# A change to a kernel

A Trainium2 kernel in raw Bass. Each change is traced through the code before it is run; then its result is given, and at the end why.

## The inputs

From the reference program:

~~~python
kernel_name = 'mk_decoder_preln_d1_seqx_r4_36b8fe'
~~~

The reference program's inputs, by name, type and shape:

~~~text
x: float32 [32, 256, 256]
ctx_768: float32 [32, 77, 192]
L0_attn_Wq: float32 [64, 256]
L0_attn_Wk: float32 [64, 256]
L0_attn_Wphi: float32 [64]
L0_attn_Wy_w: float32 [256, 256]
L0_attn_Wy_b: float32 [256]
L0_attn_We_w: float32 [256, 64]
L0_attn_We_b: float32 [256]
L0_xattn_Wq: float32 [256, 256]
L0_xattn_bq: float32 [256]
L0_xattn_Wk: float32 [192, 256]
L0_xattn_bk: float32 [256]
L0_xattn_Wv: float32 [192, 256]
L0_xattn_bv: float32 [256]
L0_xattn_Wo: float32 [256, 256]
L0_xattn_bo: float32 [256]
L0_ffn_Wr: float32 [256, 8]
L0_ffn_br: float32 [8]
L0_ffn_W1: float32 [8, 256, 512]
L0_ffn_b1: float32 [8, 512]
L0_ffn_W2: float32 [8, 512, 256]
L0_ffn_b2: float32 [8, 256]
~~~

## The kernel

This version passes the check below. Parts that the changes do not touch are left out, as marked.

~~~python
import concourse.bass as bass
from concourse import mybir
from contextlib import ExitStack
F32 = mybir.dt.float32
BF16 = mybir.dt.bfloat16
ALU = mybir.AluOpType
ACT = mybir.ActivationFunctionType
AX = mybir.AxisListType
I32 = mybir.dt.int32
B, N, C, A = 32, 256, 256, 64
CD, NK, H, D = 192, 77, 16, 16
E, F = 8, 512
P = 128
UNITS = B * N // P
PAIRS = P // 2
CHUNK = 8
STEPS = PAIRS // CHUNK
GROUPS = 4
SIDE = PAIRS // GROUPS
# ... lines 20 to 25 stand in the diff
AT_ID, AT_WEIGHT, AT_MEAN, AT_SCALE = range(C, C + 4)
ROUTE = 16 + B * N // P + TILES + 1
NO_ROW = 2.0 * B * N
EPS_RHO, EPS_DEN, EPS_LN = 1e-8, 1e-9, 1e-5
ON_POOL, ON_ACT = (2, 6), (1, 4, 7)
ON_DVE = tuple(p for p in range(CHUNK) if p not in ON_POOL + ON_ACT)
def wait(eng, sem, n):
    if isinstance(n, int) and n <= 0:
        return
    eng.wait_ge(sem, n)
def is_unit(n):
    return not isinstance(n, int) or 0 <= n < UNITS
def is_tile(t):
    return not isinstance(t, int) or 0 <= t < TILES
def is_batch(n):
    return not isinstance(n, int) or 0 <= n < B
def decoder(nc, x, ctxT, wq, wk, wphi, wy, wy_b, we, we_b, xwq, xbq, xwk, xbk, xwv, xbv, xwo, xbo,
# ... lines 43 to 46 left out
    with ExitStack() as ctx:
        def sb(name, shape, dt=F32):
            return ctx.enter_context(nc.sbuf_tensor(name, shape, dt))
# ... lines 50 to 57 stand in the diff
        eps_ln = sb("eps_ln", [P, 1])
        phi = sb("phi", [P, 1])
        selw = sb("selw", [P, SIDE, 32])
        selb = sb("selb", [3 * 32, SIDE, P], BF16)
        wq_s = sb("wq_s", [P, KC, P])
        wk_s = sb("wk_s", [P, KC, P])
        wy_s = sb("wy_s", [P, KC, C])
        we_s = sb("we_s", [P, C + 1])
        vbias = sb("vbias", [P, C])
        minus_rho = sb("minus_rho", [A, P])
        xin = sb("xin", [P, 2, C])
        xnT = sb("xnT", [P, KC, N])
# ... lines 70 to 73 left out
        k2 = sb("k2", [P, 2, N])
        q2 = sb("q2", [P, 2, 2, GROUPS, SIDE])
        vy = sb("vy", [P, 2, 2, C + 1])
        nmax = sb("nmax", [P, 1])
        ex = sb("ex", [P, N])
        rem = sb("rem", [P, N])
        parts = sb("parts", [P, 3, N], BF16)
        g3 = sb("g3", [3 * 32, 2, GROUPS, N], BF16)
        exT = sb("exT", [P, 2, P])
        ew = sb("ew", [P, 2, GROUPS, SIDE])
        ew2 = sb("ew2", [P, GROUPS, 2, SIDE])
        xres = sb("xres", [P, 2, C])
        den = sb("den", [P, 1])
        rden = sb("rden", [P, 1])
        x1 = sb("x1", [P, C])
        xwq_s = sb("xwq_s", [P, KC, C])
        xwk_s = sb("xwk_s", [CC, 2, C])
        xwv_s = sb("xwv_s", [CC, 2, C])
        xwo_s = sb("xwo_s", [P, KC, C])
        xbq_s = sb("xbq_s", [P, KC])
        xbk_s = sb("xbk_s", [P, KC])
# ... lines 95 to 97 left out
        cT = sb("cT", [CC, 2, NK])
        kT = sb("kT", [P, KC, NK])
        kbd = sb("kbd", [P, KC, H // 2, NK])
        vx = sb("vx", [NK, H, D + 1])
# ... lines 102 to 105 left out
        xn2 = sb("xn2", [P, C])
        xn2T = sb("xn2T", [P, KC, P])
        qT = sb("qT", [P, KC, P])
        hmax = sb("hmax", [P, H])
        pr = sb("pr", [P, H, NK])
        pT = sb("pT", [NK, H, P])
        hden = sb("hden", [P, H])
        att = sb("att", [P, H, D])
        attT = sb("attT", [P, KC, P])
        x1b = sb("x1b", [P, C])
        pay = sb("pay", [P, 2, ROW])
        st3 = sb("st3", [P, 6])
        sd3 = sb("sd3", [P, 1])
        xn3 = sb("xn3", [P, C])
        xn3T = sb("xn3T", [P, KC, P])
        wr_s = sb("wr_s", [P, KC, E])
        br_s = sb("br_s", [P, E])
        tri = sb("tri", [P, 2, P])
# ... lines 124 to 127 left out
        lg = sb("lg", [P, E])
# ... lines 129 to 131 left out
        oh = sb("oh", [P, E])
        base = sb("base", [P, E])
        rank = sb("rank", [P, E])
# ... lines 135 to 139 left out
        s_setup = sem("setup_vector")
        s_vb_ps = sem("vbias_psum")
        s_x_in = sem("x_loaded")
        s_ctx_in = sem("context_loaded")
# ... lines 144 to 154 left out
        s_k = sem("k_ready")
        s_vy_ps = sem("vy_in_psum")
        s_vy = sem("vy_ready")
        s_relu_dve = sem("relu_vector")
        s_relu_act = sem("relu_scalar")
        s_relu_pool = sem("relu_pool")
        s_sqrt = sem("sqrt_done")
        s_scores = sem("scores_ready")
        s_nmax = sem("negmax_ready")
        s_ex = sem("exp_ready")
# ... lines 165 to 170 left out
        s_summed = sem("pairs_summed")
        s_exT_ps = sem("exT_in_psum")
        s_exT = sem("exT_ready")
        s_ew2 = sem("ew2_ready")
        s_o_ps = sem("o_in_psum")
        s_den = sem("den_ready")
        s_rden = sem("rden_ready")
        s_x1 = sem("x1_ready")
# ... lines 179 to 182 left out
        s_xn2 = sem("ln2_rows")
        s_xn2T_ps = sem("xn2T_in_psum")
        s_xn2T = sem("xn2T_ready")
        s_qT_ps = sem("qT_in_psum")
        s_qT = sem("qT_ready")
        s_kv_ps = sem("kv_in_psum")
        s_kT = sem("kT_ready")
        s_vx = sem("vx_ready")
        s_kbd = sem("kbd_ready")
        s_xs_ps = sem("xscores_in_psum")
        s_hmax = sem("head_max_ready")
        s_sub = sem("xscores_shifted")
        s_pr = sem("probs_ready")
        s_pT_ps = sem("pT_in_psum")
        s_pT = sem("pT_ready")
        s_pv_ps = sem("pv_in_psum")
        s_hden = sem("head_den_ready")
        s_att = sem("att_ready")
        s_attT_ps = sem("attT_in_psum")
        s_attT = sem("attT_ready")
        s_x1b = sem("x1_with_bias")
        s_y_ps = sem("xattn_out_in_psum")
        s_x2 = sem("x2_ready")
# ... lines 206 to 210 left out
        s_xn3T_ps = sem("xn3T_in_psum")
        s_xn3T = sem("xn3T_ready")
        s_lg_ps = sem("logits_in_psum")
        s_lg = sem("logits_ready")
# ... lines 215 to 218 left out
        s_oh = sem("onehot_ready")
        s_rank_ps = sem("rank_in_psum")
        s_rank = sem("rank_ready")
        s_base = sem("base_moved")
# ... lines 223 to 229 left out
        stage = e[:].rearrange("p u j q n -> p (u j q n)")
# ... lines 231 to 479 left out
        def _(sp):
            for dst, src in consts:
                sp.dma_start(dst, src).then_inc(s_const, 16)
            def slot(v, b, c):
# ... lines 484 to 500 left out
                if odd and is_batch(b):
                    wait(sp, s_kv_ps, b)
                    take_waits(sp)
                    sp.dma_start(cT[:], ctxT[:, bass.ds(b, 1), :, :]).then_inc(s_ctx_in, 16)
# ... lines 505 to 508 left out
            return e[:, v_par, j, p, :]
# ... lines 510 to 519 stand in the diff
                wait(eng, s_q, 2 * (b + 1))
            wait(eng, s_summed, 32 * (v - 2) + 4 * j + 4)
        @block.gpsimd
        def _(pool):
            pool.wait_ge(s_const, 16 * len(consts))
# ... lines 525 to 531 stand in the diff
                        for p in ON_POOL:
                            op = nc.gpsimd.tensor_scalar(
                                pair_ap(cc % 2, j, p), k2[:, cc // 2, :], query(cc // 2, cc % 2, j, p), 0.0,
                                ALU.add, ALU.max)
                        op.then_inc(s_relu_pool, 1)
# ... lines 537 to 565 left out
        def _(act):
            act.wait_ge(s_const, 16 * len(consts))
            act.wait_ge(s_setup, SETUP)
# ... lines 569 to 582 stand in the diff
                            op = nc.scalar.activation(pair_ap(cc % 2, j, p), k2[:, cc // 2, :], ACT.Relu,
                                                      bias=query(cc // 2, cc % 2, j, p))
                        op.then_inc(s_relu_act, 1)
# ... lines 586 to 589 left out
                    if step == 6 and is_unit(v - 3):
                        act.wait_ge(s_mv3, v - 2)
                        wait(act, s_rs3, v - 3)
                        nc.scalar.activation(sd3[:], pay[:, 1 - c % 2, AT_SCALE:AT_SCALE + 1], ACT.Sqrt,
                                             bias=eps_ln[:]).then_inc(s_sd3, 1)
            def background(v, b, c, step):
                odd, last, pb = c % 2, (c + 1) % 2, c // 2
                nb = (pb + odd) % 2
                if step == 0:
                    if odd and is_batch(b + 1):
                        act.wait_ge(s_mv1, 2 * (b + 2))
                        wait(act, s_rs1, b + 1)
                        nc.scalar.activation(sd1[:], mv1[:, :, 1], ACT.Sqrt, bias=eps_ln[:]).then_inc(s_sd1, 1)
                    if is_unit(v - 1):
# ... lines 604 to 610 stand in the diff
                        nc.scalar.activation(els[:], lg[:], ACT.Exp, accum_out=sume[:]).then_inc(s_els, 1)
                    if is_unit(v - 3):
                        act.wait_ge(s_sub, 4 * (v - 2))
                        nc.scalar.activation(pr[:], pr[:], ACT.Exp, scale=D ** -0.5).then_inc(s_pr, 1)
# ... lines 615 to 629 stand in the diff
                        nc.scalar.activation(pT[:, 4 * g:4 * g + 4, :],
                                             bk[0:NK, :].rearrange("p (h q) -> p h q", h=4), ACT.Copy
# ... lines 632 to 660 stand in the diff
        @block.tensor
# ... lines 662 to 859 stand in the diff
            moe_matmuls(pe)
        @block.vector
        def _(dve):
            nc.vector.memset(eps_rho[:], EPS_RHO).then_inc(s_setup, 1)
            nc.vector.memset(eps_ln[:], EPS_LN).then_inc(s_setup, 1)
# ... lines 865 to 867 left out
            nc.vector.memset(we_s[:, C:C + 1], 0.0).then_inc(s_setup, 1)
            nc.vector.memset(ew2[:], 0.0).then_inc(s_setup, 1)
            dve.wait_ge(s_const, 16 * len(consts))
            nc.vector.tensor_scalar(selw[:].rearrange("p s m -> p (s m)"), stage[:, 0:512], phi[:], None, ALU.mult
                                    ).then_inc(s_setup, 1)
# ... lines 873 to 879 stand in the diff
            def ln1_stats(b):
# ... lines 881 to 889 left out
            def weigh(n, par, j, p):
                s, g = 2 * j + p // 4, p % 4
                if p % 2 == 0:
# ... lines 893 to 899 stand in the diff
            def slot(v, b, c):
# ... lines 901 to 907 stand in the diff
                        wait(dve, s_ew2, 2 * (n - 1))
                    for p in range(CHUNK):
                        if is_unit(n):
                            weigh(n, par, j, p)
                        if is_unit(vv) and p in ON_DVE:
# ... lines 913 to 925 left out
            def softmax(v, b, c, step, p):
                odd, last, pb = c % 2, (c + 1) % 2, c // 2
                nb = (pb + 1) % 2
                n = v - 1
                if is_unit(n):
# ... lines 931 to 937 stand in the diff
                        wait(dve, s_g3, 192 * n)
                        nc.vector.tensor_copy(parts[:, 0, :], ex[:]).then_inc(s_hi, 1)
                    if step == 0 and p == 7:
                        dve.wait_ge(s_hi, v)
                        nc.vector.tensor_tensor(rem[:], ex[:], parts[:, 0, :], ALU.subtract).then_inc(s_r1, 1)
# ... lines 943 to 949 left out
                if odd and is_batch(b + 1):
# ... lines 951 to 958 left out
                    if step == 2 and p == 7:
                        dve.wait_ge(s_q_ps, b + 2)
                        wait(dve, s_relu_act, 8 * (v - 1))
                        wait(dve, s_relu_pool, 8 * (v - 1))
                        wait(dve, s_relu_dve, 8 * (v - 1))
                        for i in range(2):
# ... lines 965 to 971 stand in the diff
                    wait(dve, s_o_ps, v - 2)
                    for i in range(2):
                        half = slice(A * i, A * i + A)
                        nc.vector.tensor_copy(ew2[half, :, i, :], ew[half, odd, :, :]).then_inc(s_ew2, 1)
            def residual(v, b, c, step, p):
                odd, pb = c % 2, c // 2
                nb = (pb + 1) % 2
                n = v - 2
                if is_unit(n):
# ... lines 981 to 987 stand in the diff
                        nc.vector.reciprocal(rden[:], den[:]).then_inc(s_rden, 1)
                    if step == 4 and p == 2:
                        dve.wait_ge(s_rden, n + 1)
# ... lines 991 to 997 stand in the diff
                        wait(dve, s_mv2, n)
                        nc.vector.bn_stats(st2[:], x1[:]).then_inc(s_st2, 1)
# ... lines 1000 to 1006 left out
                    if step == 5 and p == 1:
                        dve.wait_ge(s_rs2, n + 1)
# ... lines 1009 to 1022 stand in the diff
                n, z, w = v - 3, v - 4, v - 5
                if is_unit(n):
                    row = pay[:, 1 - odd, :]
                    if step == 6 and p == 3:
                        dve.wait_ge(s_x2, n + 1)
# ... lines 1028 to 1036 left out
                    if step == 7 and p == 4:
                        dve.wait_ge(s_rs3, n + 1)
                        wait(dve, s_xn3T_ps, n)
                        nc.vector.tensor_scalar(xn3[:], row[:, 0:C], row[:, AT_MEAN:AT_MEAN + 1],
# ... lines 1041 to 1050 stand in the diff
                        nc.vector.tensor_reduce(nlmax[:], lg[:], AX.X, ALU.max, negate=True).then_inc(s_lmax, 1)
                    if step == 4 and p == 6:
                        dve.wait_ge(s_lmax, z + 1)
                        nc.vector.tensor_scalar(lg[:], lg[:], nlmax[:], None, ALU.add).then_inc(s_lsub, 1)
# ... lines 1055 to 1062 left out
                    if step == 5 and p == 4:
                        dve.wait_ge(s_kmax, z + 1)
                        wait(dve, s_pos, z)
                        wait(dve, s_rank_ps, z)
                        nc.vector.tensor_scalar(oh[:], key[:], kmax[:], None, ALU.is_equal).then_inc(s_oh, 1)
# ... lines 1068 to 1077 stand in the diff
                                                       op0=ALU.mult, op1=ALU.add, accum_out=pos[:]
# ... lines 1079 to 1087 left out
            def cross(v, b, c, step, p):
                odd, pb = c % 2, c // 2
                nb = (pb + 1) % 2
                n, late = v - 2, v - 3
# ... lines 1092 to 1120 stand in the diff
                    nc.vector.tensor_reduce(hmax[:, 4 * g:4 * g + 4], bk, AX.X, ALU.max).then_inc(s_hmax, 1)
                    dve.wait_ge(s_hmax, 4 * n + g + 1)
                    nc.vector.tensor_tensor(pr[:, 4 * g:4 * g + 4, :], bk,
                                            hmax[:, 4 * g:4 * g + 4].unsqueeze(2).to_broadcast([P, 4, NK]),
                                            ALU.subtract).then_inc(s_sub, 1)
# ... lines 1126 to 1141 left out
    half = np.arange(P) // A
    selw = (m[None, None, :] == 16 * half[:, None, None] + s[None, :, None]).astype(np.float32)
    k = np.arange(96) % 32
    selb = (k[:, None, None] == 16 * half[None, None, :] + s[None, :, None]).astype(np.float32)
# ... lines 1146 to 1177 left out
~~~

## The check

Each version is built for the chip and then run in the instruction-level simulator with its race detector on. The run must end, and the outputs must be finite and agree with the reference within bounds. A version can fail by a data race, a semaphore race, a deadlock, NaN or inf, wrong values, a read of memory that it has not written, or a refusal by the build. The simulator fills memory that was never written with NaN and refuses most reads of bytes that still belong to an earlier tile. The race detector takes semaphore waits and drains, with what follows from them, as order. Queue order serves between TensorE's matmuls and transposes, except in the row-tile case below; on another engine it does not order a compute instruction's write after an earlier compute instruction's read, whatever the distance. It also counts as data races, when nothing orders them, two engines on one PSUM bank and 32-partition quadrant, reads included; two matmuls from different row tiles of one tiling mode into one bank and quadrant; and two Pool instructions in which different Q7 cores both read or both write the same 16 partitions, the cores being counted from each operand's start partition. A wait on an engine's compute instruction covers its earlier compute instructions. Most reads of SBUF or PSUM bytes last written under another tensor's name are refused, padding included.

## Change 1, to the kernel above

~~~diff
--- before.py
+++ after.py
@@ -20,6 +20,7 @@
 KC = C // P
 CC = CD // 2
 LAG = 2
+RELU_AHEAD, SQRT_AHEAD = 2, 1
 REGION = B * N + P
 TILES = B * N // P + E
 ROW = C + 4
@@ -50,8 +51,12 @@
         def sem(name):
             return ctx.enter_context(nc.semaphore(name))
         bank = [ctx.enter_context(nc.psum_tensor(f"bank{i}", [P, 512], F32)) for i in range(8)]
-        score_bank, weight_bank = bank[0:2], bank[2:4]
-        xa, xb, sa, sb_ = bank[4], bank[5], bank[6], bank[7]
+        score_bank = [bank[0][:, N * i:N * i + N] for i in range(2)]
+        weight_bank = bank[1:5]
+        work0, work1, work2 = bank[5], bank[6], bank[7]
+        out_ps, rank_ps, logit_ps = work1[:, E:E + C + 1], work0[:, 0:2 * E], work1[:, 0:E]
+        exT_ps, xn2T_ps, y_ps = work2[:, N:2 * N], work0[:, C:2 * C], work1[:, C:2 * C]
+        k_ctx_ps, v_ctx_ps = work2[:, C:C + KC * NK], work2[0:NK, 0:C]
         e = sb("e", [P, 2, STEPS, CHUNK, N])
         ident = sb("ident", [P, P])
         eps_rho = sb("eps_rho", [P, 1])
@@ -510,10 +515,10 @@
         def query(b_par, u, j, p):
             s = 2 * j + p // GROUPS
             return q2[:, b_par, u, p % GROUPS, s:s + 1]
-        def ahead(v, b, c, step):
-            if step + 1 < STEPS:
-                return v, b, c, step + 1
-            return v + 1, (b + c % 2), (c + 1) % 4, 0
+        def ahead(v, b, c, step, by):
+            if step + by < STEPS:
+                return v, b, c, step + by
+            return v + 1, (b + c % 2), (c + 1) % 4, step + by - STEPS
         def wait_relu(eng, v, b, j):
             if j == 0:
                 wait(eng, s_k, b + 1)
@@ -525,7 +530,7 @@
             pool.wait_ge(s_setup, SETUP)
             def slot(v, b, c):
                 for step in range(STEPS):
-                    vv, bb, cc, j = ahead(v, b, c, step)
+                    vv, bb, cc, j = ahead(v, b, c, step, RELU_AHEAD)
                     if is_unit(vv):
                         wait_relu(pool, vv, bb, j)
                         take_waits(pool)
@@ -569,14 +574,15 @@
             def slot(v, b, c):
                 odd, last, pb = c % 2, (c + 1) % 2, c // 2
                 for step in range(STEPS):
-                    if is_unit(v):
-                        wait(act, s_relu_dve, 8 * v + step + 1)
-                        wait(act, s_relu_pool, 8 * v + step + 1)
-                        wait(act, s_relu_act, 8 * v + step + 1)
-                        ej = e[:, odd, step, :, :]
+                    vs, _, cs, js = ahead(v, b, c, step, SQRT_AHEAD)
+                    if is_unit(vs):
+                        wait(act, s_relu_dve, 8 * vs + js + 1)
+                        wait(act, s_relu_pool, 8 * vs + js + 1)
+                        wait(act, s_relu_act, 8 * vs + js + 1)
+                        ej = e[:, cs % 2, js, :, :]
                         nc.scalar.activation(ej, ej, ACT.Sqrt, bias=eps_rho[:]).then_inc(s_sqrt, 1)
                     background(v, b, c, step)
-                    vv, bb, cc, j = ahead(v, b, c, step)
+                    vv, bb, cc, j = ahead(v, b, c, step, RELU_AHEAD)
                     if is_unit(vv):
                         wait_relu(act, vv, bb, j)
                         for p in ON_ACT:
@@ -604,7 +610,7 @@
                         act.wait_ge(s_nmax, v)
                         wait(act, s_exT_ps, v - 1)
                         wait(act, s_split, v - 1)
-                        nc.scalar.activation(ex[:], score_bank[last][:, 0:N], ACT.Exp, bias=nmax[:]).then_inc(s_ex, 1)
+                        nc.scalar.activation(ex[:], score_bank[last], ACT.Exp, bias=nmax[:]).then_inc(s_ex, 1)
                     if is_unit(v - 5):
                         act.wait_ge(s_lsub, v - 4)
                         wait(act, s_wt, v - 5)
@@ -615,15 +621,15 @@
                 if step == 1 and odd and is_batch(b + 1):
                     act.wait_ge(s_xnT_ps, b + 2)
                     wait(act, s_vy_ps, b + 1)
-                    nc.scalar.activation(xnT[:], sa[:, :].rearrange("p (k n) -> p k n", k=KC), ACT.Copy
+                    nc.scalar.activation(xnT[:], work2[:, :].rearrange("p (k n) -> p k n", k=KC), ACT.Copy
                                          ).then_inc(s_xnT, 1)
                 if step == 1 and is_unit(v - 4):
                     act.wait_ge(s_xn3T_ps, v - 3)
                     wait(act, s_lg_ps, v - 4)
-                    nc.scalar.activation(xn3T[:], sb_[:, 0:C].rearrange("p (k n) -> p k n", k=KC), ACT.Copy
+                    nc.scalar.activation(xn3T[:], work2[:, 0:C].rearrange("p (k n) -> p k n", k=KC), ACT.Copy
                                          ).then_inc(s_xn3T, 1)
                 if step in (1, 2) and is_unit(v - 3):
-                    for i, bk in ((0, xa), (1, xb)):
+                    for i, bk in ((0, work0), (1, work1)):
                         g = 2 * (step - 1) + i
                         act.wait_ge(s_pT_ps, 4 * (v - 3) + g + 1)
                         wait(act, s_pv_ps, v - 3)
@@ -632,29 +638,29 @@
                                              ).then_inc(s_pT, 1)
                 if step == 3 and odd and is_batch(b + 1):
                     act.wait_ge(s_k_ps, b + 2)
-                    nc.scalar.activation(k2[:, nb, :], sa[:, 0:N], ACT.Copy).then_inc(s_k, 1)
+                    nc.scalar.activation(k2[:, nb, :], work2[:, 0:N], ACT.Copy).then_inc(s_k, 1)
                 if step == 4:
                     if is_unit(v - 3):
                         act.wait_ge(s_attT_ps, v - 2)
                         wait(act, s_y_ps, v - 3)
-                        nc.scalar.activation(attT[:], xb[:, 0:C].rearrange("p (k n) -> p k n", k=KC), ACT.Copy
+                        nc.scalar.activation(attT[:], work0[:, 0:C].rearrange("p (k n) -> p k n", k=KC), ACT.Copy
                                              ).then_inc(s_attT, 1)
                 if step == 5:
                     if is_unit(v - 1):
                         act.wait_ge(s_exT_ps, v)
                         wait(act, s_o_ps, v - 1)
-                        nc.scalar.activation(exT[:], sa[:, 0:N].rearrange("p (k n) -> p k n", k=2), ACT.Copy
+                        nc.scalar.activation(exT[:], exT_ps.rearrange("p (k n) -> p k n", k=2), ACT.Copy
                                              ).then_inc(s_exT, 1)
                     if is_unit(v - 2):
                         act.wait_ge(s_xn2T_ps, v - 1)
                         wait(act, s_qT_ps, v - 2)
-                        nc.scalar.activation(xn2T[:], xa[:, 0:C].rearrange("p (k n) -> p k n", k=KC), ACT.Copy
+                        nc.scalar.activation(xn2T[:], xn2T_ps.rearrange("p (k n) -> p k n", k=KC), ACT.Copy
                                              ).then_inc(s_xn2T, 1)
                 if step == 6 and is_unit(v - 2):
                     act.wait_ge(s_qT_ps, v - 1)
                     wait(act, s_xs_ps, 4 * (v - 2))
                     for k in range(KC):
-                        nc.scalar.activation(qT[:, k, :], xb[:, k * P:(k + 1) * P], ACT.Identity,
+                        nc.scalar.activation(qT[:, k, :], work1[:, k * P:(k + 1) * P], ACT.Identity,
                                              bias=xbq_s[:, k:k + 1]).then_inc(s_qT, 1)
             slots(act, slot)
             moe_gelu(act)
@@ -662,198 +668,207 @@
         def _(pe):
             pe.wait_ge(s_const, 16 * len(consts))
             pe.wait_ge(s_setup, SETUP - 2)
-            nc.tensor.matmul(xa[:, 0:C], minus_rho[:], we_s[0:A, 0:C], start=True, stop=True).then_inc(s_vb_ps, 1)
+            nc.tensor.matmul(work0[:, 0:C], minus_rho[:], we_s[0:A, 0:C], start=True, stop=True).then_inc(s_vb_ps, 1)
             pe.wait_ge(s_setup, SETUP)
             def scores(v, c, step, first):
                 for p in range(first, first + GROUPS):
                     g, s = p % GROUPS, 2 * step + p // GROUPS
-                    op = nc.tensor.matmul(score_bank[c % 2][32 * g:32 * g + 32, 0:N], selw[:, s, :],
+                    op = nc.tensor.matmul(score_bank[c % 2][32 * g:32 * g + 32, :], selw[:, s, :],
                                           e[:, c % 2, step, p, :], start=(s == 0), stop=(s == SIDE - 1),
                                           tile_position=(0, 32 * g))
                 if step == STEPS - 1 and first:
                     op.then_inc(s_scores, 1)
             def spread(n, par, j, m):
                 s, g = 2 * j + m // 2, 2 * (m % 2)
-                wait(pe, s_summed, 32 * n + 4 * j + m - 1)
-                nc.tensor.matmul(weight_bank[m % 2][:, :], selb[:, s, :], g3[:, par, g:g + 2, :],
+                wait(pe, s_summed, 32 * n + 4 * j + m - 3)
+                nc.tensor.matmul(weight_bank[m][:, :], selb[:, s, :], g3[:, par, g:g + 2, :],
                                  start=True, stop=True).then_inc(s_wb, 1)
             def slot(v, b, c):
                 odd, last = c % 2, (c + 1) % 2
                 for step in range(STEPS):
                     n, par, j = (v - 1, last, step - LAG) if step >= LAG else (v - 2, odd, step + STEPS - LAG)
-                    if is_unit(v):
-                        pe.wait_ge(s_sqrt, 8 * v + step + 1)
-                        if step == 0:
-                            wait(pe, s_ex, v - 1)
                     if is_unit(n) and j == 0:
                         pe.wait_ge(s_g3, 192 * (n + 1))
                     for m in range(4):
                         if is_unit(n):
                             spread(n, par, j, m)
-                        if is_unit(v) and m % 2 == 0:
+                        if is_unit(v) and step == 0 and m == 3:
+                            pe.wait_ge(s_sqrt, 8 * v + 1)
+                            wait(pe, s_ex, v)
+                            scores(v, c, step, 0)
+                            scores(v, c, step, GROUPS)
+                        if is_unit(v) and step > 0 and m % 2 == 0:
+                            if m == 0:
+                                pe.wait_ge(s_sqrt, 8 * v + step + 1)
                             scores(v, c, step, 2 * m)
-                        if m == 1:
-                            cross(v, b, c, step)
+                        cross(v, b, c, step, m)
                         if m == 3:
                             self_attention(v, b, c, step)
             def self_attention(v, b, c, step):
                 odd, last, pb = c % 2, (c + 1) % 2, c // 2
-                nb = (pb + odd) % 2
                 if odd and is_batch(b + 1):
                     if step == 1:
                         pe.wait_ge(s_xn1, 2 * (b + 2))
                         wait(pe, s_exT, v - 1)
+                        wait(pe, s_vy, b + 1)
+                        wait(pe, s_sub, 4 * (v - 2))
+                        wait(pe, s_xn3T, v - 3)
                         for r in range(2):
                             for k in range(KC):
-                                op = nc.tensor.transpose(sa[:, k * N + r * P:k * N + r * P + P],
+                                op = nc.tensor.transpose(work2[:, k * N + r * P:k * N + r * P + P],
                                                          xin[:, r, k * P:(k + 1) * P], ident[:])
                         op.then_inc(s_xnT_ps, 1)
                     if step == 2:
                         pe.wait_ge(s_xnT, b + 2)
                         for k in range(KC):
-                            op = nc.tensor.matmul(sa[:, 0:N], wq_s[:, k, :], xnT[:, k, :],
+                            op = nc.tensor.matmul(work2[:, 0:N], wq_s[:, k, :], xnT[:, k, :],
                                                   start=(k == 0), stop=(k == KC - 1))
                         op.then_inc(s_q_ps, 1)
                     if step == 3:
                         pe.wait_ge(s_q, 2 * (b + 2))
                         for k in range(KC):
-                            op = nc.tensor.matmul(sa[:, 0:N], wk_s[:, k, :], xnT[:, k, :],
+                            op = nc.tensor.matmul(work2[:, 0:N], wk_s[:, k, :], xnT[:, k, :],
                                                   start=(k == 0), stop=(k == KC - 1))
                         op.then_inc(s_k_ps, 1)
                     if step == 5:
+                        pe.wait_ge(s_k, b + 2)
                         if is_unit(v - 1):
                             pe.wait_ge(s_exT, v)
-                        else:
-                            pe.wait_ge(s_k, b + 2)
                         for r in range(2):
                             for k in range(KC):
-                                op = nc.tensor.matmul(sa[:, r * C:(r + 1) * C], xnT[:, k, r * P:(r + 1) * P],
+                                op = nc.tensor.matmul(work2[:, r * C:(r + 1) * C], xnT[:, k, r * P:(r + 1) * P],
                                                       wy_s[:, k, :], start=(k == 0), stop=(k == KC - 1))
                         op.then_inc(s_vy_ps, 1)
                 if step == 0 and is_unit(v - 4):
                     pe.wait_ge(s_xn3, v - 3)
-                    wait(pe, s_sub, 4 * (v - 2) if is_unit(v - 3) else 4 * (v - 3))
+                    if is_unit(v - 3):
+                        pe.wait_ge(s_sub, 4 * (v - 3) + 2)
                     for k in range(KC):
-                        op = nc.tensor.transpose(sb_[:, k * P:(k + 1) * P], xn3[:, k * P:(k + 1) * P], ident[:])
+                        op = nc.tensor.transpose(work2[:, k * P:(k + 1) * P], xn3[:, k * P:(k + 1) * P], ident[:])
                     op.then_inc(s_xn3T_ps, 1)
+                if step == 2 and not odd and is_batch(b - 1):
+                    pe.wait_ge(s_ctx_in, 16 * b)
+                    pe.wait_ge(s_exT, v - 1)
+                    wait(pe, s_xn3T, v - 3)
+                    if is_batch(b):
+                        pe.wait_ge(s_vy, b + 1)
+                    for k in range(KC):
+                        for h in range(2):
+                            nc.tensor.matmul(k_ctx_ps[:, k * NK:(k + 1) * NK], xwk_s[:, h, k * P:(k + 1) * P],
+                                             cT[:, h, :], start=(h == 0), stop=(h == 1))
+                    for h in range(2):
+                        op = nc.tensor.matmul(v_ctx_ps, cT[:, h, :], xwv_s[:, h, :],
+                                              start=(h == 0), stop=(h == 1))
+                    op.then_inc(s_kv_ps, 1)
                 if step == 3 and is_unit(v - 2):
                     pe.wait_ge(s_ew2, 2 * (v - 1))
                     pe.wait_ge(s_exT, v - 1)
                     pe.wait_ge(s_vy, b)
-                    wait(pe, s_x1, v - 2)
-                    wait(pe, s_xn3T, v - 3)
                     vb = (pb + 1) % 2
                     for r in range(2):
-                        nc.tensor.matmul(sb_[:, 0:C + 1], exT[:, r, :], vy[:, vb, r, :],
+                        nc.tensor.matmul(out_ps, exT[:, r, :], vy[:, vb, r, :],
                                          start=(r == 0), stop=False)
-                    nc.tensor.matmul(sb_[:, 0:C + 1], ew2[:].rearrange("p g i s -> p (g i s)"), we_s[:],
+                    nc.tensor.matmul(out_ps, ew2[:].rearrange("p g i s -> p (g i s)"), we_s[:],
                                      start=False, stop=True).then_inc(s_o_ps, 1)
-                if step == 4:
-                    if is_unit(v - 1):
-                        pe.wait_ge(s_ex, v)
-                        if odd and is_batch(b + 1):
-                            pe.wait_ge(s_k, b + 2)
-                        if not odd and is_batch(b):
+                if step == 4 and is_unit(v - 1):
+                    pe.wait_ge(s_ex, v)
+                    if odd and is_batch(b + 1):
+                        pe.wait_ge(s_k, b + 2)
+                    if not odd:
+                        if is_batch(b - 1):
+                            pe.wait_ge(s_kT, 2 * b)
+                            pe.wait_ge(s_vx, b)
+                        if is_batch(b):
                             pe.wait_ge(s_vy, b + 1)
-                        for r in range(2):
-                            op = nc.tensor.transpose(sa[:, r * P:(r + 1) * P], ex[:, r * P:(r + 1) * P], ident[:])
-                        op.then_inc(s_exT_ps, 1)
-                    if not odd and is_batch(b - 1):
-                        pe.wait_ge(s_ctx_in, 16 * b)
-                        pe.wait_ge(s_x1, v - 1)
-                        for k in range(KC):
-                            for h in range(2):
-                                nc.tensor.matmul(sb_[:, k * NK:(k + 1) * NK], xwk_s[:, h, k * P:(k + 1) * P],
-                                                 cT[:, h, :], start=(h == 0), stop=(h == 1))
-                        for h in range(2):
-                            op = nc.tensor.matmul(sb_[0:NK, C:2 * C], cT[:, h, :], xwv_s[:, h, :],
-                                                  start=(h == 0), stop=(h == 1))
-                        op.then_inc(s_kv_ps, 1)
+                    for r in range(2):
+                        op = nc.tensor.transpose(exT_ps[:, r * P:(r + 1) * P], ex[:, r * P:(r + 1) * P], ident[:])
+                    op.then_inc(s_exT_ps, 1)
             def head_scores(n, g, bk):
                 k, h = g // 2, 4 * (g % 2)
                 nc.tensor.matmul(bk[:, 0:4 * NK], qT[:, k, :], kbd[:, k, h:h + 4, :], start=True, stop=True
                                  ).then_inc(s_xs_ps, 1)
-            def cross(v, b, c, step):
+            def cross(v, b, c, step, m):
                 n, late = v - 2, v - 3
                 if step == 7 and is_unit(n):
-                    pe.wait_ge(s_qT, 2 * (n + 1))
-                    pe.wait_ge(s_kbd, b)
-                    wait(pe, s_x2, n)
-                    head_scores(n, 0, xa)
-                    head_scores(n, 1, xb)
-                    if is_unit(v - 4):
-                        pe.wait_ge(s_base, v - 3)
-                        pe.wait_ge(s_rank, v - 3)
-                    wait(pe, s_exT, n + 2 if is_unit(n + 1) else n + 1)
-                    if c % 2 == 1 and is_batch(b + 1):
-                        pe.wait_ge(s_vy, b + 2)
-                    pe.wait_ge(s_x1, n + 1)
-                    if c % 2 == 0:
-                        pe.wait_ge(s_vx, b)
-                    head_scores(n, 2, sa)
-                    head_scores(n, 3, sb_)
-                if step in (1, 2) and is_unit(late):
+                    if m == 1:
+                        pe.wait_ge(s_qT, 2 * (n + 1))
+                        pe.wait_ge(s_kbd, b)
+                        wait(pe, s_x2, n)
+                        head_scores(n, 0, work1)
+                        wait(pe, s_exT, n + 2 if is_unit(n + 1) else n + 1)
+                        if c % 2 == 1 and is_batch(b + 1):
+                            pe.wait_ge(s_vy, b + 2)
+                        head_scores(n, 1, work2)
+                    if m == 2:
+                        if is_unit(v - 4):
+                            pe.wait_ge(s_base, v - 3)
+                            pe.wait_ge(s_rank, v - 3)
+                        head_scores(n, 2, work0)
+                    if m == 3:
+                        pe.wait_ge(s_sub, 4 * n + 1)
+                        head_scores(n, 3, work1)
+                if step in (1, 2) and m in (1, 2) and is_unit(late):
+                    i = m - 1
+                    g = 2 * (step - 1) + i
+                    bk = (work0, work1)[i]
                     pe.wait_ge(s_pr, late + 1)
-                    for i, bk in ((0, xa), (1, xb)):
-                        g = 2 * (step - 1) + i
-                        if step == 1:
-                            pe.wait_ge(s_sub, 4 * (late + 1))
-                        else:
-                            pe.wait_ge(s_pT, 4 * late + g - 1)
-                        for h in range(4):
-                            op = nc.tensor.transpose(bk[0:NK, h * P:(h + 1) * P], pr[:, 4 * g + h, :], ident[:])
-                        op.then_inc(s_pT_ps, 1)
-                if step == 3 and is_unit(late):
-                    pe.wait_ge(s_pT, 4 * (late + 1))
-                    pe.wait_ge(s_vx, b if c % 2 else b - 1)
-                    for h in range(H):
-                        op = nc.tensor.matmul(xa[:, h * (D + 1):(h + 1) * (D + 1)], pT[:, h, :], vx[:, h, :],
+                    if step == 2:
+                        pe.wait_ge(s_pT, 4 * late + g - 1)
+                    for h in range(4):
+                        op = nc.tensor.transpose(bk[0:NK, h * P:(h + 1) * P], pr[:, 4 * g + h, :], ident[:])
+                    op.then_inc(s_pT_ps, 1)
+                if step == 3 and m in (0, 1) and is_unit(late):
+                    if m == 0:
+                        pe.wait_ge(s_pT, 4 * (late + 1))
+                        pe.wait_ge(s_vx, b if c % 2 else b - 1)
+                    for h in range(m * H // 2, (m + 1) * H // 2):
+                        op = nc.tensor.matmul(work0[:, h * (D + 1):(h + 1) * (D + 1)], pT[:, h, :], vx[:, h, :],
                                               start=True, stop=True)
-                    op.then_inc(s_pv_ps, 1)
-                if step == 3 and is_unit(v - 4):
+                    if m == 1:
+                        op.then_inc(s_pv_ps, 1)
+                if step == 3 and m == 2 and is_unit(v - 4):
                     pe.wait_ge(s_xn3T, v - 3)
                     for k in range(KC):
-                        op = nc.tensor.matmul(xb[:, 0:E], xn3T[:, k, :], wr_s[:, k, :],
+                        op = nc.tensor.matmul(logit_ps, xn3T[:, k, :], wr_s[:, k, :],
                                               start=(k == 0), stop=(k == KC - 1))
                     op.then_inc(s_lg_ps, 1)
-                if step == 6 and is_unit(v - 4):
-                    pe.wait_ge(s_oh, v - 3)
-                    if is_unit(v - 2):
-                        pe.wait_ge(s_x1, v - 1)
-                    if c % 2 == 0 and is_batch(b - 1):
-                        pe.wait_ge(s_kT, 2 * b)
-                        pe.wait_ge(s_vx, b)
-                    for i in range(2):
-                        op = nc.tensor.matmul(sb_[:, E * i:E * i + E], tri[:, i, :], oh[:], start=True, stop=True)
-                    op.then_inc(s_rank_ps, 1)
-                if step == 4 and is_unit(late):
+                if step == 4 and m == 1 and is_unit(late):
                     pe.wait_ge(s_att, late + 1)
-                    wait(pe, s_lg, v - 3)
                     for k in range(KC):
-                        op = nc.tensor.transpose(xb[:, k * P:(k + 1) * P],
+                        op = nc.tensor.transpose(work0[:, k * P:(k + 1) * P],
                                                  att[:].rearrange("p h d -> p (h d)")[:, k * P:(k + 1) * P], ident[:])
                     op.then_inc(s_attT_ps, 1)
-                if step == 5:
-                    if is_unit(n):
-                        pe.wait_ge(s_xn2, n + 1)
-                        if is_unit(late):
-                            pe.wait_ge(s_att, late + 1)
-                        for k in range(KC):
-                            op = nc.tensor.transpose(xa[:, k * P:(k + 1) * P], xn2[:, k * P:(k + 1) * P], ident[:])
-                        op.then_inc(s_xn2T_ps, 1)
+                if step == 5 and m == 1 and is_unit(n):
+                    pe.wait_ge(s_xn2, n + 1)
                     if is_unit(late):
                         pe.wait_ge(s_attT, late + 1)
-                        for k in range(KC):
-                            op = nc.tensor.matmul(xb[:, C:2 * C], attT[:, k, :], xwo_s[:, k, :],
-                                                  start=(k == 0), stop=(k == KC - 1))
-                        op.then_inc(s_y_ps, 1)
-                if step == 6 and is_unit(n):
+                    for k in range(KC):
+                        op = nc.tensor.transpose(xn2T_ps[:, k * P:(k + 1) * P], xn2[:, k * P:(k + 1) * P], ident[:])
+                    op.then_inc(s_xn2T_ps, 1)
+                if step == 5 and m == 2 and is_unit(late):
+                    pe.wait_ge(s_attT, late + 1)
+                    if is_unit(n):
+                        pe.wait_ge(s_x1, n + 1)
+                    if is_unit(v - 4):
+                        pe.wait_ge(s_lg, v - 3)
+                    for k in range(KC):
+                        op = nc.tensor.matmul(y_ps, attT[:, k, :], xwo_s[:, k, :],
+                                              start=(k == 0), stop=(k == KC - 1))
+                    op.then_inc(s_y_ps, 1)
+                if step == 6 and m == 2 and is_unit(v - 4):
+                    pe.wait_ge(s_oh, v - 3)
+                    for i in range(2):
+                        op = nc.tensor.matmul(rank_ps[:, E * i:E * i + E], tri[:, i, :], oh[:], start=True, stop=True)
+                    op.then_inc(s_rank_ps, 1)
+                if step == 6 and m == 1 and is_unit(n):
                     pe.wait_ge(s_xn2T, n + 1)
                     if is_unit(late):
                         pe.wait_ge(s_x2, late + 1)
-                    for m in range(2):
+                    elif is_unit(v - 4):
+                        pe.wait_ge(s_lg, v - 3)
+                    for i in range(2):
                         for k in range(KC):
-                            op = nc.tensor.matmul(xb[:, m * P:(m + 1) * P], xwq_s[:, k, m * P:(m + 1) * P],
+                            op = nc.tensor.matmul(work1[:, i * P:(i + 1) * P], xwq_s[:, k, i * P:(i + 1) * P],
                                                   xn2T[:, k, :], start=(k == 0), stop=(k == KC - 1))
                     op.then_inc(s_qT_ps, 1)
             slots(pe, slot)
@@ -873,7 +888,7 @@
             nc.vector.tensor_copy(selb[:].rearrange("p s m -> p (s m)"), stage[0:96, 512:2560]).then_inc(s_setup, 1)
             nc.vector.tensor_copy(base[:], base0).then_inc(s_setup, 1)
             dve.wait_ge(s_vb_ps, 1)
-            nc.vector.tensor_tensor(vbias[:], xa[:, 0:C], stage[:, 2560:2816], ALU.add).then_inc(s_setup, 1)
+            nc.vector.tensor_tensor(vbias[:], work0[:, 0:C], stage[:, 2560:2816], ALU.add).then_inc(s_setup, 1)
             dve.wait_ge(s_setup, SETUP - 1)
             nc.vector.tensor_tensor(vbias[:], vbias[:], stage[:, 2816:3072], ALU.add).then_inc(s_setup, 1)
             dve.wait_ge(s_setup, SETUP)
@@ -893,7 +908,7 @@
                     dve.wait_ge(s_wb, 32 * n + 4 * j + p // 2 + 1)
                 ep = pair_ap(par, j, p)
                 op = nc.vector.tensor_tensor_reduce(
-                    out=ep, in0=ep, in1=weight_bank[p // 2 % 2][:, (p % 2) * N:(p % 2) * N + N], scale=1.0,
+                    out=ep, in0=ep, in1=weight_bank[p // 2][:, (p % 2) * N:(p % 2) * N + N], scale=1.0,
                     scalar=0.0, op0=ALU.mult, op1=ALU.add, accum_out=ew[:, par, g, s:s + 1])
                 if p % 2 == 1:
                     op.then_inc(s_summed, 1)
@@ -901,7 +916,7 @@
                 odd, last = c % 2, (c + 1) % 2
                 for step in range(STEPS):
                     n, par, j = (v - 1, last, step - LAG) if step >= LAG else (v - 2, odd, step + STEPS - LAG)
-                    vv, bb, cc, jj = ahead(v, b, c, step)
+                    vv, bb, cc, jj = ahead(v, b, c, step, RELU_AHEAD)
                     if is_unit(vv):
                         wait_relu(dve, vv, bb, jj)
                     if is_unit(n) and j == 0:
@@ -931,7 +946,7 @@
                     if step == 0 and p == 0:
                         dve.wait_ge(s_scores, v)
                         wait(dve, s_ex, n)
-                        nc.vector.tensor_reduce(nmax[:], score_bank[last][:, 0:N], AX.X, ALU.max, negate=True
+                        nc.vector.tensor_reduce(nmax[:], score_bank[last], AX.X, ALU.max, negate=True
                                                 ).then_inc(s_nmax, 1)
                     if step == 0 and p == 6:
                         dve.wait_ge(s_ex, v)
@@ -965,7 +980,7 @@
                             half = slice(A * i, A * i + A)
                             nc.vector.tensor_copy(
                                 q2[half, nb, :, :, :].rearrange("p u g s -> p (u g) s"),
-                                sa[half, 0:N].rearrange("p (w i s) -> p w i s", i=2, s=SIDE)[:, :, i, :]
+                                work2[half, 0:N].rearrange("p (w i s) -> p w i s", i=2, s=SIDE)[:, :, i, :]
                             ).then_inc(s_q, 1)
                 if step == 2 and p == 2 and is_unit(v - 2):
                     dve.wait_ge(s_summed, 32 * (v - 1))
@@ -981,7 +996,7 @@
                     if step == 4 and p == 0:
                         dve.wait_ge(s_o_ps, n + 1)
                         wait(dve, s_rden, n)
-                        nc.vector.tensor_scalar(den[:], sb_[:, C:C + 1], EPS_DEN, None, ALU.add).then_inc(s_den, 1)
+                        nc.vector.tensor_scalar(den[:], out_ps[:, C:C + 1], EPS_DEN, None, ALU.add).then_inc(s_den, 1)
                     if step == 4 and p == 1:
                         dve.wait_ge(s_den, n + 1)
                         wait(dve, s_x1, n)
@@ -991,7 +1006,7 @@
                         dve.wait_ge(s_res_in, 16 * (n + 1))
                         wait(dve, s_x1b, n)
                         wait(dve, s_xn2, n)
-                        nc.vector.scalar_tensor_tensor(x1[:], sb_[:, 0:C], rden[:], xres[:, odd, :],
+                        nc.vector.scalar_tensor_tensor(x1[:], out_ps[:, 0:C], rden[:], xres[:, odd, :],
                                                        ALU.mult, ALU.add).then_inc(s_x1, 1)
                     if step == 4 and p == 3:
                         dve.wait_ge(s_x1, n + 1)
@@ -1009,14 +1024,16 @@
                         wait(dve, s_xn2T_ps, n)
                         nc.vector.tensor_scalar(xn2[:], x1[:], mv2[:, 0:1], rs2[:], ALU.subtract, ALU.mult
                                                 ).then_inc(s_xn2, 1)
-                if step == 4 and p == 7 and not odd and is_batch(b - 1):
+                if step == 3 and p == 4 and not odd and is_batch(b - 1):
                     dve.wait_ge(s_kv_ps, b)
                     wait(dve, s_kbd, b - 1)
+                    for k in range(KC):
+                        nc.vector.tensor_scalar(kT[:, k, :], k_ctx_ps[:, k * NK:(k + 1) * NK], xbk_s[:, k:k + 1],
+                                                None, ALU.add).then_inc(s_kT, 1)
+                if step == 3 and p == 7 and not odd and is_batch(b - 1):
                     wait(dve, s_pv_ps, v - 2)
-                    for k in range(KC):
-                        nc.vector.tensor_scalar(kT[:, k, :], sb_[:, k * NK:(k + 1) * NK], xbk_s[:, k:k + 1], None,
-                                                ALU.add).then_inc(s_kT, 1)
-                    nc.vector.tensor_tensor(vx[:, :, 0:D], sb_[0:NK, C:2 * C].rearrange("p (h d) -> p h d", h=H),
+                    dve.wait_ge(s_kv_ps, b)
+                    nc.vector.tensor_tensor(vx[:, :, 0:D], v_ctx_ps.rearrange("p (h d) -> p h d", h=H),
                                             xbv_s[:].rearrange("p (h d) -> p h d", h=H), ALU.add).then_inc(s_vx, 1)
             def routing(v, b, c, step, p):
                 odd = c % 2
@@ -1041,10 +1058,12 @@
                                                 row[:, AT_SCALE:AT_SCALE + 1], ALU.subtract, ALU.mult
                                                 ).then_inc(s_xn3, 1)
                 if is_unit(z):
-                    if step == 3 and p == 7:
+                    if step == 4 and p == 4:
                         dve.wait_ge(s_lg_ps, z + 1)
+                        if is_unit(v - 2):
+                            dve.wait_ge(s_o_ps, v - 1)
                         wait(dve, s_els, z)
-                        nc.vector.tensor_tensor(lg[:], xb[:, 0:E], br_s[:], ALU.add).then_inc(s_lg, 1)
+                        nc.vector.tensor_tensor(lg[:], logit_ps, br_s[:], ALU.add).then_inc(s_lg, 1)
                     if step == 4 and p == 5:
                         dve.wait_ge(s_lg, z + 1)
                         wait(dve, s_lsub, z)
@@ -1068,10 +1087,10 @@
                     if step == 6 and p == 6:
                         dve.wait_ge(s_rank_ps, z + 1)
                         wait(dve, s_base, z)
-                        nc.vector.tensor_tensor(rank[:], sb_[:, 0:E], base[:], ALU.add).then_inc(s_rank, 1)
+                        nc.vector.tensor_tensor(rank[:], rank_ps[:, 0:E], base[:], ALU.add).then_inc(s_rank, 1)
                     if step == 6 and p == 7:
                         dve.wait_ge(s_rank, z + 1)
-                        nc.vector.tensor_tensor(base[:], sb_[:, E:2 * E], base[:], ALU.add).then_inc(s_base, 1)
+                        nc.vector.tensor_tensor(base[:], rank_ps[:, E:2 * E], base[:], ALU.add).then_inc(s_base, 1)
                     if step == 7 and p == 7:
                         wait(dve, s_posi, z)
                         nc.vector.tensor_tensor_reduce(out=rank[:], in0=oh[:], in1=rank[:], scale=1.0, scalar=0.0,
@@ -1092,29 +1111,29 @@
                 if step == 6 and p == 1 and odd and is_batch(b + 1):
                     dve.wait_ge(s_vy_ps, b + 2)
                     wait(dve, s_o_ps, v - 1)
-                    nc.vector.tensor_tensor(vy[:, nb, :, 0:C], sa[:, :].rearrange("p (r c) -> p r c", r=2),
+                    nc.vector.tensor_tensor(vy[:, nb, :, 0:C], work2[:, :].rearrange("p (r c) -> p r c", r=2),
                                             vbias[:].unsqueeze(1).to_broadcast([P, 2, C]), ALU.add).then_inc(s_vy, 1)
                 if is_unit(late):
                     if step == 3 and p == 5:
                         dve.wait_ge(s_pv_ps, late + 1)
                         wait(dve, s_att, late)
-                        pv = xa[:, 0:H * (D + 1)].rearrange("p (h d) -> p h d", h=H)
+                        pv = work0[:, 0:H * (D + 1)].rearrange("p (h d) -> p h d", h=H)
                         nc.vector.reciprocal(hden[:], pv[:, :, D]).then_inc(s_hden, 1)
                     if step == 3 and p == 6:
                         dve.wait_ge(s_hden, late + 1)
                         wait(dve, s_attT_ps, late)
-                        pv = xa[:, 0:H * (D + 1)].rearrange("p (h d) -> p h d", h=H)
+                        pv = work0[:, 0:H * (D + 1)].rearrange("p (h d) -> p h d", h=H)
                         nc.vector.tensor_tensor(att[:], pv[:, :, 0:D], hden[:].unsqueeze(2).to_broadcast([P, H, D]),
                                                 ALU.mult).then_inc(s_att, 1)
                     if step == 5 and p == 6:
                         dve.wait_ge(s_y_ps, late + 1)
                         dve.wait_ge(s_x1b, late + 1)
                         wait(dve, s_scat, 16 * (late - 1))
-                        nc.vector.tensor_tensor(pay[:, 1 - odd, 0:C], xb[:, C:2 * C], x1b[:], ALU.add
+                        nc.vector.tensor_tensor(pay[:, 1 - odd, 0:C], y_ps, x1b[:], ALU.add
                                                 ).then_inc(s_x2, 1)
                 if step == 7 and is_unit(n) and p in (2, 3, 5, 6):
                     g = (2, 3, 5, 6).index(p)
-                    bk = (xa, xb, sa, sb_)[g][:, 0:4 * NK].rearrange("p (h k) -> p h k", h=4)
+                    bk = (work1, work2, work0, work1)[g][:, 0:4 * NK].rearrange("p (h k) -> p h k", h=4)
                     dve.wait_ge(s_xs_ps, 4 * n + g + 1)
                     wait(dve, s_sub, 4 * n)
                     wait(dve, s_pT_ps, 4 * n)
~~~

### Trace

1. Hunks in order.
- Constants: `RELU_AHEAD, SQRT_AHEAD = 2, 1`.
- Banks: both score tiles become halves of bank 0. The weights take banks 1-4, and `work0/1/2` are banks 5/6/7 with named column views.
- `ahead` gains `by`. Pool, ACT and DVE relu use 2, and ACT sqrt uses 1.
- ACT reads are renamed: exp from bank 0; xnT, xn3T, k and exT from work2; pT from work0/work1; attT and xn2T from work0; qT from work1.
- PE: the `spread` wait becomes `m - 3`, and step 0 scores move behind m==3 with `s_ex` v. xnT transposes gain waits on `s_vy`, `s_sub` and `s_xn3T`. kv moves to step 2, and `cross` is split over m with new banks and waits.
- DVE: `work0` for vbias, `weight_bank[p // 2]`, kT/vx at step 3, lg at step 4 p 4 behind `s_o_ps`, rank from work0, and head scores in work1, work2, work0, work1.

2. Score bank. Can PE write bank 0 while its other half is being read? Unit v's first score waits `wait(pe, s_ex, v)`, which the exp of unit v-1 supplies. That exp follows `act.wait_ge(s_nmax, v)`, so both reads of the other half are finished. `start=(s == 0)` clears bits in a bank whose other group has ended. The exp's inputs are `s_scores` v, from slot v-1 step 7, and the DVE maximum at step 0 p 0. The latter needs only the weights from m=0, issued before m=3. This closes without a cycle.

3. Weight banks. Pair m of chunk j raises `s_summed` to 32n+4j+m+1. Bank m was last read by pair m of chunk j-1, at 32n+4(j-1)+m+1 = 32n+4j+m-3, which is exactly the new wait. Closed.

4. Relu two steps ahead. Slot v step 6 writes chunk 0 of v+1 over chunk 0 of v-1, which was weighed at slot v step 2. `wait(eng, s_summed, 32 * (v - 2) + 4 * j + 4)` asks for that. Slot v step 5 writes chunk 7 of v, and chunk 7 of v-2 was weighed at step 1. ACT's sqrt of (v, 1) at slot v step 0 needs `s_relu_act` 8v+2, raised by ACT in slot v-1 step 7. For the first unit, chunks 0 and 1 are made in slot -1 at steps 6 and 7, after q and k of batch 0 at steps 2 and 3. Closed.

5. work0 (bank 5). pT at steps 1 and 2 follows `s_pr` and `s_pT`, and pv waits for all four `s_pT`. attT waits `s_att`, xn2T waits `s_attT`, and rank follows the `s_xn2T` wait at m=1. Head 2 waits `s_base` and `s_rank`. At v=2 xn2T is the first user after the vbias read, which the SETUP wait covers. Closed for the early slots.

6. work1 (bank 6). Head 0 is read by DVE, and head 3 waits `pe.wait_ge(s_sub, 4 * n + 1)`. Logits (0:8) and out (8:265) share the bank, and DVE's lg read waits `s_o_ps` v-1. y (256:512) overlaps out's end and waits `s_x1` n+1 and `s_lg`. qT waits `s_x2`. Ordered.

7. work2 (bank 7), early slots.
- Slot -1: xnT, q, k and vy are chained by `s_xnT`, `s_q` and `s_k`.
- Slot 1: xnT waits `s_vy` 1. exT waits `s_k`, and vy waits `s_exT`.
- Slot 2: kv (v 0:256, k 256:410) waits `s_exT` 1 and `s_vy` 2. exT at step 4 waits `s_kT` 2 and `s_vx` 1. Head 1 at step 7 waits `s_exT` 2.
- Slot 3: xnT waits `s_sub` 4, and its `s_xn3T` wait is for 0, so it is skipped.
- Slot 4: xn3T of unit 0 waits `s_sub` 4(1)+2 = 6, which covers head 1 of unit 1. kv waits `s_xn3T` 1, and ACT's copy of unit 0 at step 1 supplies it, since the slot is even and has no xnT copy.

8. Slot 5 (b=2, odd, batch 3 exists). PE step 0 writes xn3T of unit 1 and raises `s_xn3T_ps` to 2. PE step 1 then runs `wait(pe, s_xn3T, v - 3)`, that is `s_xn3T >= 2`, before `op.then_inc(s_xnT_ps, 1)`. Who supplies the 2? `s_xn3T` is raised once per unit: unit 0 in slot 4 made it 1, and unit 1's copy is in slot 5 step 1 on ACT.

9. What stands before that copy on ACT? In the same step ACT runs, in this order:
- `if step == 1 and odd and is_batch(b + 1): act.wait_ge(s_xnT_ps, b + 2)`, i.e. 4, then the xnT copy;
- `if step == 1 and is_unit(v - 4): act.wait_ge(s_xn3T_ps, v - 3)`, then the xn3T copy that raises `s_xn3T`.

Is 4 already there? The xnT transposes ran for slots -1, 1 and 3, so the value is 3. The fourth increment is PE's own, behind the wait of step 8. ACT waits for PE's xnT transposes, and PE waits for ACT's xn3T copy further down ACT's stream.

10. Could another increment free it? The printed PE code raises `s_xnT_ps` only after those transposes, and the printed ACT code raises `s_xn3T` only after the second copy. A wait on ACT's sequence holds all later ACT instructions, since ACT is strict FIFO by the Trainium skill's TensorE page. Before the change the two transposes used different banks (`sa` and `sb_`) and PE's step 1 had no `s_xn3T` wait, so the ACT order was harmless. Sharing work2 makes the new wait needed and the unchanged ACT order fatal. Had the PE wait been absent, the transposes would have overwritten an unread xn3T.

11. Remaining places, briefly. DVE's vx at step 3 p 7 in slot 4 waits `s_pv_ps` 2, raised by PE at step 3 m=1 after `s_vx` b-1 = 1, which slot 2 provided, so there is no cycle. DVE's lg at step 4 p 4 waits `s_o_ps`, issued by PE at step 3 m=3 with no need of lg. Pool's `s_kbd` lines are left out.

12. Weighing. No race shows in slots -1 to 4 on banks 0-7, and the new slices fit their 512 columns. The cycle of steps 8 and 9 does not depend on timing: the first odd slot with v-4 a unit and a next batch, v=5, stops PE and ACT for ever, and DVE and Pool then starve. The forecast is a deadlock.

Verdict before the run: it deadlocks (chance of passing: 3 in 100).

### Result

The version deadlocked.

~~~text
DeadlockException: Deadlock detected!
simulate(): machine quiescent with 20 timeline(s) still parked — deadlock:
  core 0 I-10317: parked on SemWait { wait: SyncWait { sync_type: semaphore, id: 131, ant_name: Some("weights_in_psum"), wait_mode: sem_ge_imm, wait_value: Some(129), wait_reg: None }, receive_overhead_ns: 7 }
  core 0 I-1057: parked on SemWait { wait: SyncWait { sync_type: semaphore, id: 116, ant_name: Some("k_ready"), wait_mode: sem_ge_imm, wait_value: Some(4), wait_reg: None }, receive_overhead_ns: 8 }
  core 0 I-184: parked on SemWait { wait: SyncWait { sync_type: semaphore, id: 129, ant_name: Some("split_ready"), wait_mode: sem_ge_imm, wait_value: Some(6), wait_reg: None }, receive_overhead_ns: 0 }
  core 0 I-2290: parked on SemWait { wait: SyncWait { sync_type: semaphore, id: 111, ant_name: Some("xnT_in_psum"), wait_mode: sem_ge_imm, wait_value: Some(4), wait_reg: None }, receive_overhead_ns: 4 }
[cut]
~~~

## Trying a fix

Steps 8 and 9 found it: `s_xn3T` 2 against `s_xnT_ps` 4 at v=5. `weights_in_psum` 129 = 32*4+1 is the spread stopped behind PE's step 1; `k_ready` 4 follows. The message is cut before either wait. ACT must copy xn3T first; PE's wait guards work2.

~~~diff
--- before.py
+++ after.py
@@ -619,4 +619,9 @@
                         act.wait_ge(s_sub, 4 * (v - 2))
                         nc.scalar.activation(pr[:], pr[:], ACT.Exp, scale=D ** -0.5).then_inc(s_pr, 1)
+                if step == 1 and is_unit(v - 4):
+                    act.wait_ge(s_xn3T_ps, v - 3)
+                    wait(act, s_lg_ps, v - 4)
+                    nc.scalar.activation(xn3T[:], work2[:, 0:C].rearrange("p (k n) -> p k n", k=KC), ACT.Copy
+                                         ).then_inc(s_xn3T, 1)
                 if step == 1 and odd and is_batch(b + 1):
                     act.wait_ge(s_xnT_ps, b + 2)
@@ -624,9 +629,4 @@
                     nc.scalar.activation(xnT[:], work2[:, :].rearrange("p (k n) -> p k n", k=KC), ACT.Copy
                                          ).then_inc(s_xnT, 1)
-                if step == 1 and is_unit(v - 4):
-                    act.wait_ge(s_xn3T_ps, v - 3)
-                    wait(act, s_lg_ps, v - 4)
-                    nc.scalar.activation(xn3T[:], work2[:, 0:C].rearrange("p (k n) -> p k n", k=KC), ACT.Copy
-                                         ).then_inc(s_xn3T, 1)
                 if step in (1, 2) and is_unit(v - 3):
                     for i, bk in ((0, work0), (1, work1)):
~~~

PE's xn3T transposes at step 0 need nothing from ACT's step 1, so the copy now runs, raises `s_xn3T` to v-3 and frees the xnT transposes, whose copy comes next. `s_lg_ps` v-4 comes from the slot before, so the new order adds no cycle. No count or space changes. The remaining risk lies in slots after 5 and the left-out expert code, never reached before; the printed waits there look closed. A pass is likely. Chance of passing: 82 in 100.

The patched version passed the check.

The pass confirms the cause and that the new order adds no cycle; the patched version was not run on a chip. One statement in the try is false: the message is not "cut before either wait", since it prints `xnT_in_psum` with a wait value of 4, which is ACT's wait; PE's wait for `s_xn3T` is not among the printed lines. The patch cures the fault, keeps every bank and PE wait, and gives up no part of the change.

## Why change 1 failed

A wait at the head of ACT's in-order queue holds every increment below it, so ACT must raise what a PE wait needs before it waits for an increment that PE makes only after that wait; the Trainium skill's TensorE page gives the strict FIFO. The semaphore cycle would hang a chip too (not run).

The trace in hindsight. Steps 8 and 9 decided it, and the run bears them out. Step 5 leans on the value of SETUP, whose definition is left out, and step 11 names Pool's `s_kbd` lines as left out. The patched version keeps every bank, relu lead and PE wait and differs only in ACT's order, so its pass shows that the check finds no fault in the shared banks and the longer lead, the slots after 5 included.

To carry over. When two results are moved into one buffer, such as a PSUM bank, and a reuse wait is added on the producer, compare the evacuating engine's program order with the producer's order, in every slot where both results occur. Where one in-order engine copies both out, its copy of the earlier result must stand before its wait for the later one.
